# A change to a kernel

A Trainium2 kernel in raw Bass. Each change is traced through the code before it is run; then its result is given, and at the end why.

## The inputs

From the reference program:

~~~python
kernel_name = 'mk_conv_seq_d2_conv_nhwc384_r4_8acd6d'
~~~

The reference program's inputs, by name, type and shape:

~~~text
x: float32 [16, 16, 16, 96]
L0_conv_n1_g: float32 [96]
L0_conv_n1_b: float32 [96]
L0_conv_w_in: float32 [96, 192]
L0_conv_b_in: float32 [192]
L0_conv_k_conv: float32 [3, 3, 1, 192]
L0_conv_on_g: float32 [192]
L0_conv_on_b: float32 [192]
L0_conv_w_out: float32 [192, 96]
L0_conv_b_out: float32 [96]
L0_conv_n2_g: float32 [96]
L0_conv_n2_b: float32 [96]
L0_conv_w1: float32 [96, 384]
L0_conv_b1: float32 [384]
L0_conv_w2: float32 [384, 96]
L0_conv_b2: float32 [96]
L1_conv_norm1_scale: float32 [96]
L1_conv_norm1_bias: float32 [96]
L1_conv_Wu: float32 [96, 96]
L1_conv_bu: float32 [96]
L1_conv_Wg: float32 [96, 96]
L1_conv_bg: float32 [96]
L1_conv_A: float32 [96, 96]
L1_conv_norm2_scale: float32 [96]
L1_conv_norm2_bias: float32 [96]
L1_conv_mlp_w1: float32 [96, 384]
L1_conv_mlp_b1: float32 [384]
L1_conv_mlp_w2: float32 [384, 96]
L1_conv_mlp_b2: float32 [96]
~~~

## The kernel

This version passes the check below. Parts that the changes do not touch are left out, as marked.

~~~python
from contextlib import ExitStack
import concourse.bass as bass
from concourse import mybir
F32 = mybir.dt.float32
F32R = mybir.dt.float32r
ALU = mybir.AluOpType
ACT = mybir.ActivationFunctionType
IMAGES, SIDE, D = 16, 16, 96
INNER, HIDDEN, STEPS = 2 * D, 4 * D, 8
DECAY, GAIN = 0.6, 0.4
P = 128
TOKENS = SIDE * SIDE
TILES = IMAGES // 2
TILE = 2 * TOKENS
CHUNKS = TILE // P
HB = INNER - P
HJ = HIDDEN // P
ROW = SIDE + 1
IMG = ROW * ROW
LEAD = ROW + 1
TAPS = [(dy, dx) for dy in (-1, 0, 1) for dx in (-1, 0, 1)]
EPS0, EPS1 = 1e-5, 1e-6
COLS = (["n1_g", "n1_b", "b_inA", "b_inB"] + [f"kA{t}" for t in range(9)] + [f"kB{t}" for t in range(9)]
# ... lines 24 to 27 left out
W1 = {"Wu": (0, 96), "Wg": (96, 192), "A": (192, 288), "m1": (288, 672), "m2": (672, 960)}
def tile_known(t):
    return not isinstance(t, int) or 0 <= t < TILES
def is_last(t):
    return isinstance(t, int) and t == TILES - 1
def wait(engine, sem, count):
    if not isinstance(count, int) or count > 0:
        engine.wait_ge(sem, count)
def build(nc, x, cols_d, rows_d, w0_d, w1_d, mix_d, ident_d, out):
    x_d = x.rearrange("(t i p) f -> t p i f", i=2, p=P)
    out_d = out.rearrange("(t i p) f -> t p i f", i=2, p=P)
    with ExitStack() as ctx:
        def sb(name, cols, dt=F32, rows=P):
            return ctx.enter_context(nc.sbuf_tensor(name, [rows, cols], dt))
        def sem(name):
            return ctx.enter_context(nc.semaphore(name))
        bank = [ctx.enter_context(nc.psum_tensor(f"bank{b}", [P, 512], F32)) for b in range(8)]
# ... lines 45 to 47 left out
        w1 = sb("w1", 960)
        mix = sb("mix", 2 * TOKENS)
        ident = sb("ident", P)
        ones = sb("ones", P)
        onbA, onbB = sb("onbA", P), sb("onbB", P)
        wi_f, w1_f, m1_f, w3_f = sb("wi_f", 384), sb("w1_f", 384), sb("m1_f", 384), sb("w3_f", 288)
        wi_h, w1_h, m1_h, w3_h = (sb(n, c, F32R) for n, c in (("wi_h", 384), ("w1_h", 384), ("m1_h", 384), ("w3_h", 288)))
        wi_l, w1_l, m1_l, w3_l = (sb(n, c, F32R) for n, c in (("wi_l", 384), ("w1_l", 384), ("m1_l", 384), ("w3_l", 288)))
        woA_f, woB_f = sb("woA_f", D), sb("woB_f", D)
        woA, woB0, woB1 = sb("woA", D), sb("woB0", D), sb("woB1", D)
        a_i, a_half, wuT = sb("a_i", D), sb("a_half", D), sb("wuT", D)
        bias = sb("bias", 16)
        brow = sb("brow", D)
        B = {n: bias[:, k:k + 1] for k, n in enumerate(
            ["inA", "inB", "b1_0", "b1_1", "b1_2", "m1_0", "m1_1", "m1_2", "u", "u_neg_half", "g_half", "v_half"])}
        def col(name, n=P):
            k = COLS.index(name)
            return cols[0:n, k:k + 1]
        x_all = sb("x_all", TILES * CHUNKS * D)
        st1, mv1, rs1, ng1 = sb("st1", 24), sb("mv1", 8), sb("rs1", 4), sb("ng1", 4)
        st2, mv2, rs2, ng2 = sb("st2", 24), sb("mv2", 8), sb("rs2", 4), sb("ng2", 4)
        stm, mvm, rsm = sb("stm", 24), sb("mvm", 8), sb("rsm", 4)
        st3, mv3, rs3 = sb("st3", 24), sb("mv3", 8), sb("rs3", 4)
        st4, mv4, rs4, ng4 = sb("st4", 24), sb("mv4", 8), sb("rs4", 4), sb("ng4", 4)
# ... lines 72 to 76 left out
        SPAN_A, SPAN_B = LEAD + 2 * IMG + LEAD, LEAD + IMG + LEAD
        pA, pB = sb("pA", SPAN_A), sb("pB", SPAN_B)
        cA, cB = sb("cA", (2 * SIDE + 1) * SIDE), sb("cB", TOKENS)
        local = sb("local", 2 * 2 * INNER)
        mixed = sb("mixed", 2 * 2 * INNER)
        mcA, mcB = sb("mcA", TILE), sb("mcB", TOKENS)
        xb, x2 = sb("xb", CHUNKS * D), sb("x2", CHUNKS * D)
        hid = sb("hid", HJ * TILE)
        th, nu, vh, q, h8 = (sb(n, TILE) for n in ("th", "nu", "vh", "q", "h8"))
        x4, x4b, y = sb("x4", CHUNKS * D), sb("x4b", CHUNKS * D), sb("y", CHUNKS * D)
        hid1 = sb("hid1", HJ * TILE)
        s = {n: sem(n) for n in (
            "cols_loaded", "ident_loaded", "rows_loaded", "w0_loaded", "w0_loaded2", "mix_loaded", "w1_loaded", "ones_set", "pads_zero", "prep", "prep_psum",
            "x_loaded", "bn1_step", "mv1_ready", "ln1_step", "xn1_ready", "trx_done", "x1_split", "x1_lo",
            "p_psum", "p_ready", "tap0_done", "conv_step", "cT_done", "local_ready", "mix_done", "mixed_ready",
            "bnm_step", "mvm_ready", "lnm_step", "mtr_done", "mc_ready", "wout_done", "xb_ready", "x2_ready",
            "bn2_step", "mv2_ready", "ln2_step", "xn2_ready", "x2b_ready", "tr2_done", "x2_split", "x2_lo",
            "hid_psum", "gelu_done", "w2_done", "x3_ready",
            "bn3_step", "mv3_ready", "ln3_step", "xn3_ready", "tr3_done", "x3_split", "x3_lo", "ugv_psum",
            "ugv_ready", "bits_set", "seeded", "step_done", "q_ready", "h8_ready", "trh_done", "x4_ready",
            "bn4_step", "mv4_ready", "ln4_step", "xn4_ready", "x4b_ready", "tr4_done", "x4_split", "x4_lo",
            "hid1_psum", "gelu1_done", "m2_done", "y_ready", "y_stored")}
        block = ctx.enter_context(nc.Block())
        def x_tile(t):
            return x_all[:, bass.ts(t, CHUNKS * D)]
        def half(h):
            return slice(h * TOKENS, (h + 1) * TOKENS)
        def rec(k, h):
            return bank[REC_BANK[2 * h + k % 2]][0:D, 0:TOKENS]
# ... lines 106 to 119 left out
        def vgu_bank(t):
            return (2, 3, T_BANK) if isinstance(t, int) and t == 0 else M1_BANK
        def tap_views(k):
            dy, dx = TAPS[k]
            at = LEAD + dy * ROW + dx
            shifted = (pA[:, at:at + (2 * SIDE + 1) * ROW], pB[:, at:at + SIDE * ROW])
            return [(acc[:, :].rearrange("c (r w) -> c r w", w=SIDE),
                     src.rearrange("c (r w) -> c r w", w=ROW)[:, :, 0:SIDE])
                    for acc, src in zip((cA, cB), shifted)]
        @block.sync
        def _(sp):
            sp.dma_start(x_tile(0).rearrange("p (i f) -> p i f", i=2), x_d[0]).then_inc(s["x_loaded"], 16)
            sp.dma_start(w0[:, 0:W0_EARLY], w0_d[:, 0:W0_EARLY]).then_inc(s["w0_loaded"], 16)
            sp.dma_start(w0[:, W0_EARLY:], w0_d[:, W0_EARLY:]).then_inc(s["w0_loaded2"], 16)
            def load_x(t):
                sp.wait_ge(s["x_loaded"], 16 * t)
                sp.dma_start(x_tile(t).rearrange("p (i f) -> p i f", i=2), x_d[t]).then_inc(s["x_loaded"], 16)
            load_x(1)
            sp.dma_start(mix[:, :].rearrange("p (k n) -> p k n", k=2),
                         mix_d.rearrange("(k p) n -> p k n", p=P)).then_inc(s["mix_loaded"], 16)
            load_x(2)
            sp.dma_start(w1[:, :], w1_d).then_inc(s["w1_loaded"], 16)
            for t in range(3, TILES):
                load_x(t)
# ... lines 144 to 149 left out
        def _(pool):
            pool.memset(ones[:, :], 1.0).then_inc(s["ones_set"], 1)
            for constant, value in ((power, -0.5), (minus, -1.0), (eps0, EPS0), (eps1, EPS1)):
                pool.memset(constant[:, :], value).then_inc(s["ones_set"], 1)
            for zeroed in (pA, pB, woB0, woB1):
                pool.memset(zeroed[:, :], 0.0).then_inc(s["pads_zero"], 1)
            pool.wait_ge(s["ones_set"], 5)
            def split_low(lo, v, hi):
                return pool.tensor_tensor(lo[0:D, :], v[0:D, :], hi[0:D, :].bitcast(F32), ALU.subtract)
            def inverse_std(rs, mv, eps, step, done):
                pool.tensor_tensor(rs[:, :], mv[:, 1:8:2], eps[:, :], ALU.add).then_inc(step, 1)
                pool.wait_ge(step, done + 1)
                pool.tensor_tensor(rs[:, :], rs[:, :], power[:, :], ALU.pow).then_inc(step, 1)
            def minus_mean(ng, mv, step):
                pool.tensor_tensor(ng[:, :], mv[:, 0:8:2], minus[:, :], ALU.mult).then_inc(step, 1)
            def normalize(xn, v, ng, rs, ready):
                for k in range(CHUNKS):
                    pool.tensor_scalar(xn[:, k * D:(k + 1) * D], v[:, k * D:(k + 1) * D], ng[:, k:k + 1],
                                       rs[:, k:k + 1], ALU.add, ALU.mult).then_inc(ready, 1)
            def add_row(res, v, row, ready):
                pool.tensor_tensor(res.rearrange("p (k c) -> p k c", c=D),
                                   v.rearrange("p (k c) -> p k c", c=D),
                                   row.unsqueeze(1).broadcast_to([P, CHUNKS, D]), ALU.add).then_inc(ready, 1)
            def body0(i):
                n, f, c, m, g = i + 2, i + 1, i, i - 1, i - 2
                if tile_known(f):
                    pool.wait_ge(s["x1_split"], 2 * f + 2)
                    wait(pool, s["p_psum"], 2 * f)
                    split_low(xl1, xc1, xh1).then_inc(s["x1_lo"], 1)
                if tile_known(g):
                    add_row(x_tile(g), x2[:, :], rows[:, D:2 * D], s["x2b_ready"])
                if tile_known(n):
                    pool.wait_ge(s["mv1_ready"], 4 * n + 4)
                    wait(pool, s["xn1_ready"], 4 * n)
                    minus_mean(ng1, mv1, s["ln1_step"])
                    inverse_std(rs1, mv1, eps0, s["ln1_step"], 4 * n + 1)
                    pool.wait_ge(s["ln1_step"], 4 * n + 3)
                    pool.tensor_tensor(ng1[:, :], ng1[:, :], rs1[:, :], ALU.mult).then_inc(s["ln1_step"], 1)
                if tile_known(g):
                    pool.wait_ge(s["x2_split"], 2 * g + 2)
                    wait(pool, s["hid_psum"], 3 * g)
                    split_low(xl2, xc2, xh2).then_inc(s["x2_lo"], 1)
                if tile_known(m):
                    pool.wait_ge(s["mvm_ready"], 4 * m + 4)
                    inverse_std(rsm, mvm, eps0, s["lnm_step"], 2 * m)
                    pool.wait_ge(s["mv2_ready"], 4 * m + 4)
                    minus_mean(ng2, mv2, s["ln2_step"])
                    inverse_std(rs2, mv2, eps0, s["ln2_step"], 3 * m + 1)
                    wait(pool, s["tr2_done"], m)
                    pool.wait_ge(s["ln2_step"], 3 * m + 3)
                if tile_known(c):
                    pool.wait_ge(s["x_loaded"], 16 * c + 16)
                    if isinstance(i, int) and i == 0:
                        pool.wait_ge(s["prep"], PREP_BROW)
                    wait(pool, s["x2_ready"], 4 * c)
                    add_row(xb[:, :], x_tile(c), brow[:, :], s["xb_ready"])
                if tile_known(m):
                    normalize(xn2, x2, ng2, rs2, s["xn2_ready"])
            def ln3_std(n):
                if tile_known(n):
                    pool.wait_ge(s["mv3_ready"], 4 * n + 4)
                    wait(pool, s["xn3_ready"], 4 * n)
                    inverse_std(rs3, mv3, eps1, s["ln3_step"], 2 * n)
            def ln3_low(f):
                if tile_known(f):
                    pool.wait_ge(s["x3_split"], 2 * f + 2)
                    wait(pool, s["ugv_psum"], 3 * f)
                    split_low(xl3, xc3, xh3).then_inc(s["x3_lo"], 1)
            def head(i):
                if i == TILES - 2:
                    ln3_std(0)
                if i == TILES - 1:
                    ln3_low(0)
                    ln3_std(1)
            def turn():
                body0(TILES + 1)
                ln3_low(1)
                ln3_std(2)
# ... lines 228 to 242 left out
            run(pool, body0, body1, turn, head)
        @block.scalar
        def _(act):
            act.dma_start(cols[:, :], cols_d).then_inc(s["cols_loaded"], 16)
            act.dma_start(ident[:, :], ident_d).then_inc(s["ident_loaded"], 16)
            act.dma_start(rows[:, :], rows_d.broadcast_to([P, 3 * D])).then_inc(s["rows_loaded"], 16)
            def split_high(xc, xh, src, done):
                act.activation(xc, src, ACT.Copy).then_inc(done, 1)
                act.activation(xh, src, ACT.Copy).then_inc(done, 1)
            def gelu0(g, banks):
                wait(act, s["w2_done"], g)
                for j in range(HJ):
                    act.wait_ge(s["hid_psum"], 3 * g + j + 1)
                    act.activation(hid[:, j * TILE:(j + 1) * TILE], bank[banks[j]][:, :], ACT.Gelu,
                                   bias=B[f"b1_{j}"]).then_inc(s["gelu_done"], 1)
            def split3(f):
                if tile_known(f):
                    act.wait_ge(s["tr3_done"], f + 1)
                    wait(act, s["x3_lo"], f)
                    wait(act, s["ugv_psum"], 3 * f)
                    split_high(xc3[0:D, :], xh3[0:D, :], bank[T_BANK][0:D, :], s["x3_split"])
            def normalize1(n):
                if not tile_known(n):
                    return
                act.wait_ge(s["ln1_step"], 4 * n + 4)
                act.wait_ge(s["x_loaded"], 16 * n + 16)
                wait(act, s["trx_done"], n)
                xt = x_tile(n)
                for k in range(CHUNKS):
                    act.activation(xn1[:, k * D:(k + 1) * D], xt[:, k * D:(k + 1) * D], ACT.Identity,
                                   bias=ng1[:, k:k + 1], scale=rs1[:, k:k + 1]).then_inc(s["xn1_ready"], 1)
            def padded_images(f):
                if not tile_known(f):
                    return
                act.wait_ge(s["p_psum"], 2 * f + 2)
                if isinstance(f, int) and f == 0:
                    act.wait_ge(s["pads_zero"], 4)
                    act.wait_ge(s["prep"], PREP_BIAS0)
                padded = (pA[:, LEAD:LEAD + 2 * IMG].rearrange("c (i r w) -> c i r w", i=2, w=ROW),
                          pB[:, LEAD:LEAD + IMG].rearrange("c (i r w) -> c i r w", i=1, w=ROW))
                for grp, psum in enumerate((bank[2][:, :], bank[3][:, 0:TOKENS])):
                    wait(act, s["conv_step"], 16 * f + grp - 1)
                    act.activation(padded[grp][:, :, 0:SIDE, 0:SIDE],
                                   psum.rearrange("c (i r w) -> c i r w", r=SIDE, w=SIDE),
                                   ACT.Identity, bias=B[("inA", "inB")[grp]]).then_inc(s["p_ready"], 1)
                for grp, (acc, src) in enumerate(tap_views(0)):
                    wait(act, s["cT_done"], 2 * f + grp - 1)
                    act.wait_ge(s["p_ready"], 2 * f + 1 + grp)
                    act.activation(acc, src, ACT.Copy, scale=col(("kA0", "kB0")[grp]))\
                       .then_inc(s["tap0_done"], 1)
            def body0(i):
                n, f, m, g = i + 2, i + 1, i - 1, i - 2
                if tile_known(m):
                    for k in range(2):
                        if k == 0:
                            act.wait_ge(s["cT_done"], 2 * m + 2)
                            wait(act, s["mix_done"], 2 * m)
                        act.activation(local[:, k * 384:(k + 1) * 384], bank[4 + k][:, 0:384],
                                       ACT.Copy).then_inc(s["local_ready"], 1)
                if isinstance(i, int) and i == TILES:
                    split3(0)
                if tile_known(f):
                    act.wait_ge(s["trx_done"], f + 1)
                    wait(act, s["x1_lo"], f)
                    wait(act, s["p_psum"], 2 * f)
                    split_high(xc1[0:D, :].rearrange("c (i p a) -> c i a p", i=2, a=2),
                               xh1[0:D, :].rearrange("c (i p a) -> c i a p", i=2, a=2),
                               bank[0][0:D, :].rearrange("c (i a p) -> c i a p", i=2, a=2), s["x1_split"])
                if tile_known(m):
                    wait(act, s["mtr_done"], m)
                    wait(act, s["mvm_ready"], 4 * m)
                    for a in range(2):
                        act.wait_ge(s["mix_done"], 2 * m + a + 1)
                        act.activation(mixed[:, a * 384:(a + 1) * 384], bank[4 + a][:, 0:384],
                                       ACT.Copy).then_inc(s["mixed_ready"], 1)
                if tile_known(g):
                    act.wait_ge(s["tr2_done"], g + 1)
                    wait(act, s["x2_lo"], g)
                    wait(act, s["hid_psum"], 3 * g)
                    split_high(xc2[0:D, :], xh2[0:D, :], bank[1][0:D, :], s["x2_split"])
                if tile_known(m):
                    act.wait_ge(s["mtr_done"], m + 1)
                    wait(act, s["wout_done"], m)
                    act.activation(mcA[:, :], bank[4][:, :], ACT.Copy).then_inc(s["mc_ready"], 1)
                    act.activation(mcB[:, :], bank[5][:, 0:TOKENS], ACT.Copy).then_inc(s["mc_ready"], 1)
                first_w_in = isinstance(i, int) and i == -1
                if first_w_in:
                    padded_images(f)
                else:
                    normalize1(n)
                if isinstance(i, int) and i == TILES:
                    evac_ugv(0)
                    for k in range(2):
                        act.wait_ge(s["bits_set"], 2 * k + 2)
                        seed(0, k)
                if tile_known(g) and not is_last(g):
                    gelu0(g, (6, 7, 6))
                if not first_w_in:
                    padded_images(f)
                else:
                    normalize1(n)
            def evac_ugv(c):
                v_bank, g_bank, u_bank = vgu_bank(c)
                act.wait_ge(s["ugv_psum"], 3 * c + 1)
                wait(act, s["seeded"], 14 * c)
                act.activation(vh[0:D, :], bank[v_bank][0:D, :], ACT.Identity,
                               bias=B["v_half"][0:D]).then_inc(s["ugv_ready"], 1)
                act.wait_ge(s["ugv_psum"], 3 * c + 2)
                wait(act, s["q_ready"], QS * c)
                act.activation(th[0:D, :], bank[g_bank][0:D, :], ACT.Tanh, bias=B["g_half"][0:D],
                               scale=0.5).then_inc(s["ugv_ready"], 1)
                act.wait_ge(s["ugv_psum"], 3 * c + 3)
                wait(act, s["h8_ready"], c)
                act.activation(nu[0:D, :], bank[u_bank][0:D, :], ACT.Identity, bias=B["u_neg_half"][0:D],
                               scale=-0.5).then_inc(s["ugv_ready"], 1)
                act.wait_ge(s["ugv_ready"], 3 * c + 1)
            def seed(c, k):
                if tile_known(c):
                    for h in range(2):
                        if k != 1:
                            wait(act, s["q_ready"], QS * c + (2 * k - 2 + h if k else h - 1))
                        act.activation(rec(k, h), vh[0:D, half(h)], ACT.Copy).then_inc(s["seeded"], 1)
            def turn():
                seed(0, 2)
                seed(0, 3)
                body0(TILES + 1)
                seed(0, 4)
                split3(1)
                seed(0, 5)
                seed(0, 6)
                gelu0(TILES - 1, M1_BANK)
                act.preload_act_table(ACT.Gelu_apprx_tanh)
            def body1(i):
                f, c, m, g = i + 1, i, i - 1, i - 2
                def gelu(j):
                    if tile_known(g):
                        if j == 0:
                            wait(act, s["m2_done"], g)
                        act.wait_ge(s["hid1_psum"], 3 * g + j + 1)
                        act.activation(hid1[:, j * TILE:(j + 1) * TILE], bank[M1_BANK[j]][:, :],
                                       ACT.Gelu_apprx_tanh, bias=B[f"m1_{j}"]).then_inc(s["gelu1_done"], 1)
# ... lines 384 to 404 left out
        def _(dve):
            def stats(st, mv, chunk, step, ready, t, between):
                for k in range(CHUNKS):
                    dve.bn_stats(st[:, 6 * k:6 * k + 6], chunk(k)).then_inc(step, 1)
                between(0)
                dve.wait_ge(step, 4 * t + 4)
                between(1)
                for k in range(CHUNKS):
                    dve.bn_aggr(mv[:, 2 * k:2 * k + 2], st[:, 6 * k:6 * k + 6]).then_inc(ready, 1)
            count = [0]
            def prep(instruction):
                count[0] += 1
                instruction.then_inc(s["prep"], 1)
                return count[0]
            def prep_now():
                return count[0]
            def split_weight(v, hi, lo, width, done):
                dve.wait_ge(s["prep"], done)
                high = prep(dve.tensor_copy(hi[0:D, 0:width], v[0:D, 0:width]))
                dve.wait_ge(s["prep"], high)
                return prep(dve.tensor_tensor(lo[0:D, 0:width], v[0:D, 0:width],
                                              hi[0:D, 0:width].bitcast(F32), ALU.subtract))
            def w0s(name, n=P):
                return w0[0:n, W0[name][0]:W0[name][1]]
            def w1s(name, n=P):
                return w1[0:n, W1[name][0]:W1[name][1]]
            def scaled(res, v, factor, scale2=None):
                return prep(dve.tensor_scalar(res, v, factor, scale2, ALU.mult, ALU.bypass if scale2 is None else ALU.mult))
            def setup_w_in():
                dve.wait_ge(s["cols_loaded"], 16)
                dve.wait_ge(s["w0_loaded"], 16)
                done = scaled(wi_f[0:D, :], w0s("w_in", D), col("n1_g", D))
                done = split_weight(wi_f, wi_h, wi_l, 384, done)
                assert done == PREP_WIN
            def setup0():
                dve.wait_ge(s["ones_set"], 1)
                scaled(onbA[:, :], ones[:, :], col("on_bA"))
                scaled(onbB[:, :], ones[:, :], col("on_bB"))
                scaled(woA_f[:, :], w0s("w_outA"), col("on_gA"))
                done = scaled(woB_f[:, :], w0s("w_outB"), col("on_gB"))
                assert done == PREP_WOUT
                dve.wait_ge(s["prep_psum"], 1)
                for k, name in enumerate(("inA", "inB", "b1_0", "b1_1", "b1_2")):
                    done = prep(dve.tensor_tensor(B[name], bank[4][:, k:k + 1],
                                                  col({"inA": "b_inA", "inB": "b_inB"}.get(name, name)), ALU.add))
                assert done == PREP_BIAS0
                dve.wait_ge(s["prep_psum"], 2)
                dve.wait_ge(s["rows_loaded"], 16)
                done = prep(dve.tensor_tensor(brow[:, :], bank[5][:, 0:D], rows[:, 0:D], ALU.add))
                assert done == PREP_BROW
                dve.wait_ge(s["prep_psum"], 3)
                dve.wait_ge(s["pads_zero"], 4)
                for res, v, lo, hi in ((woA, woA_f, 0, P), (woB0, woB_f, 0, HB), (woB1, woB_f, HB, P)):
                    done = prep(dve.scalar_tensor_tensor(out=res[lo:hi, :], in0=bank[6][lo:hi, 0:D],
# ... lines 459 to 464 left out
            def setup1():
                dve.wait_ge(s["w1_loaded"], 16)
                prep(dve.tensor_tensor(a_i[0:D, :], w1s("A", D), ident[0:D, 0:D], ALU.subtract))
                done = scaled(a_half[0:D, :], w1s("A", D), 0.5)
                dve.wait_ge(s["prep_psum"], 4)
                done = prep(dve.tensor_copy(wuT[0:D, :], bank[7][0:D, 0:D]))
                assert done == PREP_WUT
                dve.wait_ge(s["prep_psum"], 5)
                bu = prep(dve.tensor_tensor(B["u"][0:D], bank[6][0:D, 0:1], col("bu", D), ALU.add))
                assert bu == PREP_BU
                prep(dve.tensor_tensor(B["g_half"][0:D], bank[6][0:D, 1:2], col("bg", D), ALU.add))
                for j in range(HJ):
                    prep(dve.tensor_tensor(B[f"m1_{j}"], bank[6][:, 2 + j:3 + j], col(f"m1_{j}"), ALU.add))
                assert prep_now() == PREP_BG + HJ
            def setup2():
                dve.wait_ge(s["prep"], PREP_BG)
                scaled(B["u_neg_half"][0:D], B["u"][0:D], -0.5)
                scaled(B["g_half"][0:D], B["g_half"][0:D], 0.5)
                scaled(w3_f[0:D, 0:2 * D], w1[0:D, 0:2 * D], col("s3", D))
                dve.wait_ge(s["prep_psum"], 6)
                done = scaled(w3_f[0:D, 2 * D:3 * D], bank[7][0:D, P:P + D], col("s3", D), 0.5)
                split_weight(w3_f, w3_h, w3_l, 3 * D, done)
                scaled(B["v_half"][0:D], bank[7][0:D, 2 * P:2 * P + 1], 0.5)
                done = scaled(m1_f[0:D, :], w1s("m1", D), col("s4", D))
                done = split_weight(m1_f, m1_h, m1_l, 384, done)
                assert done == PREP_ALL
            def residual3(e, psum):
                dve.wait_ge(s["x2b_ready"], e + 1)
                dve.wait_ge(s["w2_done"], e + 1)
                dve.tensor_tensor(x_tile(e), psum[:, 0:384], x_tile(e), ALU.add).then_inc(s["x3_ready"], 1)
            def normalize(xn, v, mv, rs, ready):
                for k in range(CHUNKS):
                    dve.tensor_scalar(xn[:, k * D:(k + 1) * D], v[:, k * D:(k + 1) * D],
                                      mv[:, 2 * k:2 * k + 1], rs[:, k:k + 1],
                                      ALU.subtract, ALU.mult).then_inc(ready, 1)
            def ln3_stats(n, between=lambda h: None):
                dve.wait_ge(s["x3_ready"], n + 1)
                wait(dve, s["ln3_step"], 2 * n)
                wait(dve, s["xn3_ready"], 4 * n)
                xt = x_tile(n)
                stats(st3, mv3, lambda k: xt[:, k * D:(k + 1) * D], s["bn3_step"], s["mv3_ready"], n, between)
            def ln3_normalize(n):
                if tile_known(n):
                    dve.wait_ge(s["ln3_step"], 2 * n + 2)
                    wait(dve, s["tr3_done"], n)
                    normalize(xn3, x_tile(n), mv3, rs3, s["xn3_ready"])
            def head(i):
                if i == TILES - 2:
                    ln3_stats(0)
                if i == TILES - 1:
                    ln3_normalize(0)
                    ln3_stats(1)
            def body0(i):
                n, c, m, e = i + 2, i, i - 1, i - 3
                def tap(k, groups=(0, 1)):
                    if not tile_known(c):
                        return
                    for grp in groups:
                        acc, src = tap_views(k)[grp]
                        if k == 1:
                            dve.wait_ge(s["tap0_done"], 2 * c + 1 + grp)
                        else:
                            dve.wait_ge(s["conv_step"], 16 * c + 2 * k - 3 + grp)
                        dve.scalar_tensor_tensor(out=acc, in0=src, scalar=col(f"k{'AB'[grp]}{k}"), in1=acc,
                                                 op0=ALU.mult, op1=ALU.add).then_inc(s["conv_step"], 1)
                if isinstance(i, int) and i == -1:
                    setup_w_in()
                if isinstance(i, int) and i == 2:
                    setup2()
                if tile_known(n):
                    dve.wait_ge(s["x_loaded"], 16 * n + 16)
                    wait(dve, s["ln1_step"], 4 * n)
                    xt = x_tile(n)
                    stats(st1, mv1, lambda k: xt[:, k * D:(k + 1) * D], s["bn1_step"], s["mv1_ready"], n,
                          between=lambda grp: tap(1, [grp]))
                else:
                    tap(1)
                if isinstance(i, int) and i == -1:
# ... lines 543 to 561 left out
                if tile_known(m):
# ... lines 563 to 567 left out
                    for k in range(CHUNKS):
                        dve.scalar_tensor_tensor(out=x2[:, k * D:(k + 1) * D], in0=bank[1][:, k * D:(k + 1) * D],
                                                 scalar=rsm[:, k:k + 1], in1=xb[:, k * D:(k + 1) * D],
                                                 op0=ALU.mult, op1=ALU.add).then_inc(s["x2_ready"], 1)
                    tap(8, [0])
                    wait(dve, s["ln2_step"], 3 * m)
# ... lines 574 to 578 left out
            def step(c, k, halves=(0, 1)):
                if tile_known(c):
                    for h in halves:
                        dve.wait_ge(s["step_done"], 14 * c + 2 * k + h + 1)
                        dve.scalar_tensor_tensor(out=q[0:D, half(h)], in0=th[0:D, half(h)], scalar=1.0,
                                                 in1=rec(k, h), op0=ALU.add, op1=ALU.mult)\
                           .then_inc(s["q_ready"], 1)
            def first_q(c):
                dve.wait_ge(s["ugv_ready"], 3 * c + 3)
                dve.scalar_tensor_tensor(out=q[0:D, :], in0=th[0:D, :], scalar=1.0, in1=nu[0:D, :],
                                         op0=ALU.add, op1=ALU.mult).then_inc(s["q_ready"], 1)
            def last_h(c):
                wait(dve, s["trh_done"], c)
                dve.wait_ge(s["q_ready"], QS * c + QS)
                dve.scalar_tensor_tensor(out=h8[0:D, :], in0=nu[0:D, :], scalar=-2.0, in1=q[0:D, :],
                                         op0=ALU.mult, op1=ALU.add).then_inc(s["h8_ready"], 1)
            def turn():
                first_q(0)
                for k in range(3):
                    step(0, k)
                residual3(TILES - 2, bank[7])
                step(0, 3)
                step(0, 4)
                ln3_stats(2, between=lambda h: step(0, 5, [h]))
                step(0, 6)
                last_h(0)
                residual3(TILES - 1, bank[T_BANK])
                ln3_normalize(2)
# ... lines 607 to 649 left out
        def _(pe):
            def wc0(name, lo=0, hi=None, n=P):
                a, b = W0[name]
                return w0[0:n, a + lo:b if hi is None else a + hi]
            def wc1(name, lo=0, hi=None, n=P):
                a, b = W1[name]
                return w1[0:n, a + lo:b if hi is None else a + hi]
            def setup_bias():
                pe.wait_ge(s["cols_loaded"], 16)
                pe.wait_ge(s["w0_loaded"], 16)
                pe.matmul(bank[4][:, 0:1], wc0("w_in", 0, 128, D), col("n1_b", D), start=True, stop=True)
                pe.matmul(bank[4][:, 1:2], wc0("w_in", 128, 256, D), col("n1_b", D), start=True, stop=False)
                pe.matmul(bank[4][:, 1:2], wc0("w_in", 256, 384, D), col("n1_b", D), start=False, stop=True)
                pe.wait_ge(s["w0_loaded2"], 16)
                for j in range(HJ):
                    last = pe.matmul(bank[4][:, 2 + j:3 + j], wc0("w1", j * P, (j + 1) * P, D), col("n2_b", D),
                                     start=True, stop=True)
                last.then_inc(s["prep_psum"], 1)
            def setup_w_out():
                pe.wait_ge(s["prep"], PREP_WOUT)
                pe.matmul(bank[5][:, 0:D], onbA[:, :], wc0("w_outA"), start=True, stop=False)
                pe.matmul(bank[5][:, 0:D], onbB[0:HB, :], wc0("w_outB", n=HB), start=False, stop=True)\
                  .then_inc(s["prep_psum"], 1)
                pe.matmul(bank[6][:, 0:D], ones[:, :], woA_f[:, :], start=True, stop=False)
                pe.matmul(bank[6][:, 0:D], ones[0:HB, :], woB_f[0:HB, :], start=False, stop=True)\
                  .then_inc(s["prep_psum"], 1)
            def setup1():
                pe.wait_ge(s["w1_loaded"], 16)
                pe.transpose(bank[7][0:D, 0:D], wc1("Wu", n=D), ident[0:D, 0:D]).then_inc(s["prep_psum"], 1)
                pe.matmul(bank[6][0:D, 0:1], wc1("Wu", n=D), col("c3", D), start=True, stop=True)
                pe.matmul(bank[6][0:D, 1:2], wc1("Wg", n=D), col("c3", D), start=True, stop=True)
                for j in range(HJ):
                    last = pe.matmul(bank[6][:, 2 + j:3 + j], wc1("m1", j * P, (j + 1) * P, D), col("c4", D),
                                     start=True, stop=True)
                last.then_inc(s["prep_psum"], 1)
            def setup2():
                pe.wait_ge(s["prep"], PREP_BU)
                pe.matmul(bank[7][0:D, P:P + D], wuT[0:D, :], a_i[0:D, :], start=True, stop=True)
                pe.matmul(bank[7][0:D, 2 * P:2 * P + 1], a_i[0:D, :], B["u"][0:D], start=True, stop=True)\
                  .then_inc(s["prep_psum"], 1)
            def transposes(dst, src, done):
                for k in range(CHUNKS):
                    last = pe.transpose(dst[0:D, k * P:(k + 1) * P], src[:, k * D:(k + 1) * D], ident[:, :])
                last.then_inc(done, 1)
            def three_passes(dst, wh, wl, xh, xl, first=True, last=True):
                pe.matmul(dst, wh, xh, start=first, stop=False)
                pe.matmul(dst, wh, xl, start=False, stop=False)
                return pe.matmul(dst, wl, xh, start=False, stop=last)
            def mlp1(g, j, psum):
                if j == 0:
                    pe.wait_ge(s["x2_lo"], g + 1)
                    pe.wait_ge(s["x2_split"], 2 * g + 2)
                    wait(pe, s["gelu_done"], 3 * g)
                w = slice(P * j, P * (j + 1))
                three_passes(psum[:, :], w1_h[0:D, w], w1_l[0:D, w], xh2[0:D, :], xl2[0:D, :])\
                    .then_inc(s["hid_psum"], 1)
            def mlp2(e, j, psum):
                pe.wait_ge(s["gelu_done"], 3 * e + max(j + 1, 2))
                for k in range(CHUNKS):
                    last = pe.matmul(psum[:, k * D:(k + 1) * D],
                                     hid[:, j * TILE + k * P:j * TILE + (k + 1) * P],
                                     wc0("w2", j * D, (j + 1) * D), start=(j == 0 and k == 0),
                                     stop=(j == HJ - 1), skip_group_check=True)
                if j == HJ - 1:
                    last.then_inc(s["w2_done"], 1)
            def ln3_transposes(f):
                pe.wait_ge(s["xn3_ready"], 4 * f + 4)
                if isinstance(f, int) and f == 1:
                    pe.wait_ge(s["ugv_ready"], 3)
                else:
                    wait(pe, s["x4_ready"], f - 1)
                transposes(bank[T_BANK], xn3, s["tr3_done"])
            def ugv(f, k):
                if k == 0:
                    pe.wait_ge(s["x3_lo"], f + 1)
                    pe.wait_ge(s["x3_split"], 2 * f + 2)
                    if isinstance(f, int) and f == 0:
                        pe.wait_ge(s["p_ready"], 2 * TILES)
                    else:
                        wait(pe, s["y_ready"], f - 2)
                w = slice((2, 1, 0)[k] * D, ((2, 1, 0)[k] + 1) * D)
                three_passes(bank[vgu_bank(f)[k]][0:D, :], w3_h[0:D, w], w3_l[0:D, w],
                             xh3[0:D, :], xl3[0:D, :]).then_inc(s["ugv_psum"], 1)
            def ln2_transposes(g):
                pe.wait_ge(s["xn2_ready"], 4 * g + 4)
                pe.wait_ge(s["x2_ready"], 4 * g + 4)
                transposes(bank[1], xn2, s["tr2_done"])
            def set_bits():
                for k in range(2):
                    if k == 0:
                        pe.wait_ge(s["mc_ready"], 2 * TILES)
                    else:
                        pe.wait_ge(s["ugv_ready"], 2)
                    for h in range(2):
                        pe.matmul(rec(k, h), a_half[0:D, :], xc1[0:D, half(h)], start=True, stop=True)\
                          .then_inc(s["bits_set"], 1)
            def rec_step(c, k):
                if tile_known(c):
                    for h in range(2):
                        pe.wait_ge(s["seeded"], 14 * c + 2 * k + h + 1)
                        pe.wait_ge(s["q_ready"], QS * c + max(2 * k + h, 1))
                        pe.matmul(rec(k, h), a_half[0:D, :], q[0:D, half(h)], start=False, stop=True,
                                  skip_group_check=True).then_inc(s["step_done"], 1)
            def body0(i):
# ... lines 754 to 784 left out
                if tile_known(m):
                    pe.wait_ge(s["local_ready"], 2 * m + 2)
                    if isinstance(i, int) and i == 1:
                        pe.wait_ge(s["mix_loaded"], 16)
                    for a in range(2):
                        for k in range(2):
# ... lines 791 to 812 left out
                if tile_known(f):
                    pe.wait_ge(s["x1_lo"], f + 1)
                    pe.wait_ge(s["x1_split"], 2 * f + 2)
                    if isinstance(i, int) and i == -1:
                        pe.wait_ge(s["prep"], PREP_WIN)
                    wait(pe, s["p_ready"], 2 * f)
                    three_passes(bank[2][:, :], wi_h[0:D, 0:P], wi_l[0:D, 0:P], xh1[0:D, :], xl1[0:D, :])\
# ... lines 820 to 832 left out
                                  start=True, stop=False)
                        last = pe.matmul(bank[1][:, k * D:(k + 1) * D], mcB[:, a * P:(a + 1) * P],
                                         (woB0, woB1)[im][:, :], start=False, stop=True)
                    last.then_inc(s["wout_done"], 1)
                if isinstance(i, int) and i == TILES:
                    set_bits()
                if tile_known(g) and not is_last(g):
                    if isinstance(i, int) and i == 2:
                        pe.wait_ge(s["prep"], PREP_ALL)
                    mlp1(g, 0, bank[6])
                    wait(pe, s["x3_ready"], g)
                    mlp1(g, 1, bank[7])
                    pe.wait_ge(s["gelu_done"], 3 * g + 1)
                    mlp1(g, 2, bank[6])
            def turn():
                last = TILES - 1
                rec_step(0, 0)
                mlp2(last - 1, 0, bank[7])
                rec_step(0, 1)
# ... lines 852 to 867 left out
                for k in range(3):
                    ugv(1, k)
            def ln4_transposes(m):
                pe.wait_ge(s["xn4_ready"], 4 * m + 4)
                pe.wait_ge(s["x4_ready"], m + 1)
                if tile_known(m + 2):
                    pe.wait_ge(s["x3_split"], 2 * (m + 2) + 2)
                transposes(bank[T_BANK], xn4, s["tr4_done"])
            def body1(i):
                f, c, m, g = i + 1, i, i - 1, i - 2
                def m1(j):
                    if tile_known(g):
                        if j == 0:
                            pe.wait_ge(s["x4_lo"], g + 1)
                            pe.wait_ge(s["x4_split"], 2 * g + 2)
                        if tile_known(c):
                            pe.wait_ge(s["ugv_ready"], 3 * c + j + 1)
                        elif j == 0:
                            pe.wait_ge(s["y_ready"], g)
                        w = slice(P * j, P * (j + 1))
                        three_passes(bank[M1_BANK[j]][:, :], m1_h[0:D, w], m1_l[0:D, w], xh4[0:D, :], xl4[0:D, :])\
                            .then_inc(s["hid1_psum"], 1)
                def m2(j):
                    if tile_known(g):
                        pe.wait_ge(s["gelu1_done"], 3 * g + j + 1)
                        for k in range(CHUNKS):
                            last = pe.matmul(bank[V_BANK][:, k * D:(k + 1) * D],
                                             hid1[:, j * TILE + k * P:j * TILE + (k + 1) * P],
                                             wc1("m2", j * D, (j + 1) * D), start=(j == 0 and k == 0),
                                             stop=(j == HJ - 1), skip_group_check=True)
                        if j == HJ - 1:
                            last.then_inc(s["m2_done"], 1)
# ... lines 900 to 907 left out
                                            ident[0:D, 0:D])
                    last.then_inc(s["trh_done"], 1)
                m1(0)
                m1(1)
                rec_step(c, 0)
                m1(2)
                rec_step(c, 1)
                if tile_known(f):
                    ln3_transposes(f)
                if is_last(m):
                    ln4_transposes(m)
                m2(0)
                rec_step(c, 2)
                m2(1)
                rec_step(c, 3)
                m2(2)
                rec_step(c, 4)
                if tile_known(m) and not is_last(m):
                    ln4_transposes(m)
                rec_step(c, 5)
                if tile_known(f):
                    ugv(f, 0)
                rec_step(c, 6)
                if tile_known(f):
                    ugv(f, 1)
                    ugv(f, 2)
            run(pe, body0, body1, turn)
QS = 2 * STEPS - 1
T_BANK = 0
V_BANK = 6
M1_BANK = (V_BANK, 7, 1)
REC_BANK = (4, 2, 5, 3)
PREP_WIN = 3
PREP_WOUT = 7
PREP_BIAS0 = 12
PREP_BROW = 13
PREP_WOC = 16
PREP_W1 = 19
PREP_WUT = 22
PREP_BU = 23
PREP_BG = 24
PREP_ALL = 37
VECTORS = {
    "n1_g": "L0_conv_n1_g", "n1_b": "L0_conv_n1_b", "n2_g": "L0_conv_n2_g", "n2_b": "L0_conv_n2_b",
    "s3": "L1_conv_norm1_scale", "c3": "L1_conv_norm1_bias", "bu": "L1_conv_bu", "bg": "L1_conv_bg",
    "s4": "L1_conv_norm2_scale", "c4": "L1_conv_norm2_bias"}
def kernel(**inputs):
    import numpy as np
    import concourse.bacc as bacc
    from concourse.bass_utils import run_bass_kernel_spmd
    a = {k: np.asarray(v) for k, v in inputs.items()}
    cols = np.zeros((P, len(COLS)), np.float32)
    def put(name, v):
        cols[:len(v), COLS.index(name)] = v
    def put_inner(name, v):
        k = {"k": lambda g: name.replace("?", g)}["k"]
        put(k("A"), v[:P])
        put(k("B"), np.concatenate([v[P:], v[P:]]))
    for name, source in VECTORS.items():
# ... lines 967 to 985 left out
    w1 = np.zeros((P, 960), np.float32)
# ... lines 987 to 999 left out
    args = [nc.dram_tensor(f"in_{n}", v.shape, F32, kind="ExternalInput").ap() for n, v in arrays.items()]
    out = nc.dram_tensor("out", (IMAGES * P, 2 * D), F32, kind="ExternalOutput").ap()
# ... lines 1002 to 1005 left out
~~~

## The check

Each version is built for the chip and then run in the instruction-level simulator with its race detector on. The run must end, and the outputs must be finite and agree with the reference within bounds. A version can fail by a data race, a semaphore race, a deadlock, NaN or inf, wrong values, a read of memory that it has not written, or a refusal by the build. The simulator fills memory that was never written with NaN and refuses most reads of bytes that still belong to an earlier tile.

## Change 1, to the kernel above

~~~diff
--- before.py
+++ after.py
@@ -55,11 +55,11 @@
         wi_l, w1_l, m1_l, w3_l = (sb(n, c, F32R) for n, c in (("wi_l", 384), ("w1_l", 384), ("m1_l", 384), ("w3_l", 288)))
         woA_f, woB_f = sb("woA_f", D), sb("woB_f", D)
         woA, woB0, woB1 = sb("woA", D), sb("woB0", D), sb("woB1", D)
-        a_i, a_half, wuT = sb("a_i", D), sb("a_half", D), sb("wuT", D)
+        a_i, a_half, wuT, wuai = sb("a_i", D), sb("a_half", D), sb("wuT", D), sb("wuai", D)
         bias = sb("bias", 16)
         brow = sb("brow", D)
         B = {n: bias[:, k:k + 1] for k, n in enumerate(
-            ["inA", "inB", "b1_0", "b1_1", "b1_2", "m1_0", "m1_1", "m1_2", "u", "u_neg_half", "g_half", "v_half"])}
+            ["inA", "inB", "b1_0", "b1_1", "b1_2", "m1_0", "m1_1", "m1_2", "u", "g", "u_neg_half", "g_half", "v_half"])}
         def col(name, n=P):
             k = COLS.index(name)
             return cols[0:n, k:k + 1]
@@ -86,7 +86,7 @@
         x4, x4b, y = sb("x4", CHUNKS * D), sb("x4b", CHUNKS * D), sb("y", CHUNKS * D)
         hid1 = sb("hid1", HJ * TILE)
         s = {n: sem(n) for n in (
-            "cols_loaded", "ident_loaded", "rows_loaded", "w0_loaded", "w0_loaded2", "mix_loaded", "w1_loaded", "ones_set", "pads_zero", "prep", "prep_psum",
+            "cols_loaded", "ident_loaded", "rows_loaded", "w0_loaded", "w0_loaded2", "mix_loaded", "w1_loaded", "ones_set", "pads_zero", "prep", "prep_psum", "prep_high", "prep_low",
             "x_loaded", "bn1_step", "mv1_ready", "ln1_step", "xn1_ready", "trx_done", "x1_split", "x1_lo",
             "p_psum", "p_ready", "tap0_done", "conv_step", "cT_done", "local_ready", "mix_done", "mixed_ready",
             "bnm_step", "mvm_ready", "lnm_step", "mtr_done", "mc_ready", "wout_done", "xb_ready", "x2_ready",
@@ -170,6 +170,11 @@
                 pool.tensor_tensor(res.rearrange("p (k c) -> p k c", c=D),
                                    v.rearrange("p (k c) -> p k c", c=D),
                                    row.unsqueeze(1).broadcast_to([P, CHUNKS, D]), ALU.add).then_inc(ready, 1)
+            def setup2():
+                for count, low, v, high in ((8, w3_l, w3_f, w3_h), (9, m1_l, m1_f, m1_h)):
+                    pool.wait_ge(s["prep_high"], count)
+                    pool.tensor_tensor(low[0:D, :], v[0:D, :], high[0:D, :].bitcast(F32), ALU.subtract)\
+                        .then_inc(s["prep_low"], 1)
             def body0(i):
                 n, f, c, m, g = i + 2, i + 1, i, i - 1, i - 2
                 if tile_known(f):
@@ -192,6 +197,8 @@
                 if tile_known(m):
                     pool.wait_ge(s["mvm_ready"], 4 * m + 4)
                     inverse_std(rsm, mvm, eps0, s["lnm_step"], 2 * m)
+                    if isinstance(i, int) and i == 1:
+                        setup2()
                     pool.wait_ge(s["mv2_ready"], 4 * m + 4)
                     minus_mean(ng2, mv2, s["ln2_step"])
                     inverse_std(rs2, mv2, eps0, s["ln2_step"], 3 * m + 1)
@@ -249,6 +256,25 @@
             def split_high(xc, xh, src, done):
                 act.activation(xc, src, ACT.Copy).then_inc(done, 1)
                 act.activation(xh, src, ACT.Copy).then_inc(done, 1)
+            def setup2():
+                act.wait_ge(s["prep"], PREP_BG)
+                for name, source, scale in (("u_neg_half", "u", -0.5), ("g_half", "g", 0.5)):
+                    act.activation(B[name][0:D], B[source][0:D], ACT.Copy, scale=scale).then_inc(s["prep_high"], 1)
+                act.wait_ge(s["w1_loaded"], 16)
+                act.wait_ge(s["prep_psum"], 6)
+                act.activation(B["v_half"][0:D], bank[7][0:D, 2 * P:2 * P + 1], ACT.Copy, scale=0.5)\
+                   .then_inc(s["prep_high"], 1)
+                act.activation(w3_f[0:D, 0:2 * D], w1[0:D, 0:2 * D], ACT.Copy, scale=col("s3", D))\
+                   .then_inc(s["prep_high"], 1)
+                act.activation(wuai[0:D, :], bank[7][0:D, P:P + D], ACT.Copy, scale=0.5).then_inc(s["prep_high"], 1)
+                act.activation(m1_f[0:D, :], w1[0:D, W1["m1"][0]:W1["m1"][1]], ACT.Copy, scale=col("s4", D))\
+                   .then_inc(s["prep_high"], 1)
+                act.wait_ge(s["prep_high"], 5)
+                act.activation(w3_f[0:D, 2 * D:3 * D], wuai[0:D, :], ACT.Copy, scale=col("s3", D))\
+                   .then_inc(s["prep_high"], 1)
+                act.wait_ge(s["prep_high"], 7)
+                act.activation(w3_h[0:D, :], w3_f[0:D, :], ACT.Copy).then_inc(s["prep_high"], 1)
+                act.activation(m1_h[0:D, :], m1_f[0:D, :], ACT.Copy).then_inc(s["prep_high"], 1)
             def gelu0(g, banks):
                 wait(act, s["w2_done"], g)
                 for j in range(HJ):
@@ -472,22 +498,10 @@
                 dve.wait_ge(s["prep_psum"], 5)
                 bu = prep(dve.tensor_tensor(B["u"][0:D], bank[6][0:D, 0:1], col("bu", D), ALU.add))
                 assert bu == PREP_BU
-                prep(dve.tensor_tensor(B["g_half"][0:D], bank[6][0:D, 1:2], col("bg", D), ALU.add))
+                prep(dve.tensor_tensor(B["g"][0:D], bank[6][0:D, 1:2], col("bg", D), ALU.add))
                 for j in range(HJ):
                     prep(dve.tensor_tensor(B[f"m1_{j}"], bank[6][:, 2 + j:3 + j], col(f"m1_{j}"), ALU.add))
-                assert prep_now() == PREP_BG + HJ
-            def setup2():
-                dve.wait_ge(s["prep"], PREP_BG)
-                scaled(B["u_neg_half"][0:D], B["u"][0:D], -0.5)
-                scaled(B["g_half"][0:D], B["g_half"][0:D], 0.5)
-                scaled(w3_f[0:D, 0:2 * D], w1[0:D, 0:2 * D], col("s3", D))
-                dve.wait_ge(s["prep_psum"], 6)
-                done = scaled(w3_f[0:D, 2 * D:3 * D], bank[7][0:D, P:P + D], col("s3", D), 0.5)
-                split_weight(w3_f, w3_h, w3_l, 3 * D, done)
-                scaled(B["v_half"][0:D], bank[7][0:D, 2 * P:2 * P + 1], 0.5)
-                done = scaled(m1_f[0:D, :], w1s("m1", D), col("s4", D))
-                done = split_weight(m1_f, m1_h, m1_l, 384, done)
-                assert done == PREP_ALL
+                assert prep_now() == PREP_ALL
             def residual3(e, psum):
                 dve.wait_ge(s["x2b_ready"], e + 1)
                 dve.wait_ge(s["w2_done"], e + 1)
@@ -529,8 +543,6 @@
                                                  op0=ALU.mult, op1=ALU.add).then_inc(s["conv_step"], 1)
                 if isinstance(i, int) and i == -1:
                     setup_w_in()
-                if isinstance(i, int) and i == 2:
-                    setup2()
                 if tile_known(n):
                     dve.wait_ge(s["x_loaded"], 16 * n + 16)
                     wait(dve, s["ln1_step"], 4 * n)
@@ -839,6 +851,8 @@
                 if tile_known(g) and not is_last(g):
                     if isinstance(i, int) and i == 2:
                         pe.wait_ge(s["prep"], PREP_ALL)
+                        pe.wait_ge(s["prep_high"], 9)
+                        pe.wait_ge(s["prep_low"], 2)
                     mlp1(g, 0, bank[6])
                     wait(pe, s["x3_ready"], g)
                     mlp1(g, 1, bank[7])
@@ -914,12 +928,12 @@
                 rec_step(c, 1)
                 if tile_known(f):
                     ln3_transposes(f)
-                if is_last(m):
-                    ln4_transposes(m)
                 m2(0)
                 rec_step(c, 2)
                 m2(1)
                 rec_step(c, 3)
+                if is_last(m):
+                    ln4_transposes(m)
                 m2(2)
                 rec_step(c, 4)
                 if tile_known(m) and not is_last(m):
@@ -946,7 +960,7 @@
 PREP_WUT = 22
 PREP_BU = 23
 PREP_BG = 24
-PREP_ALL = 37
+PREP_ALL = PREP_BG + HJ
 VECTORS = {
     "n1_g": "L0_conv_n1_g", "n1_b": "L0_conv_n1_b", "n2_g": "L0_conv_n2_g", "n2_b": "L0_conv_n2_b",
     "s3": "L1_conv_norm1_scale", "c3": "L1_conv_norm1_bias", "bu": "L1_conv_bu", "bg": "L1_conv_bg",
~~~

### Trace

1. Hunks in order.
- SBUF gains `wuai` [128, 96] F32. `B` gains a column `g`, so names after `u` shift by one column of `bias`.
- Semaphores `prep_high` and `prep_low` are added.
- Pool gains `setup2`: waits on `prep_high` 8 and 9, writes `w3_l` and `m1_l`, increments `prep_low`.
- Pool `body0` calls `setup2()` at i == 1, between `inverse_std(rsm, ...)` and the `mv2_ready` wait.
- Scalar gains a definition `setup2`: nine activations, each incrementing `prep_high`; reads bank 7, `w1`, `bias`; writes `bias`, `w3_f`, `wuai`, `m1_f`, `w3_h`, `m1_h`.
- Vector: the sum for `g_half` now lands in `B["g"]`, the vector `setup2` is removed, and the assertion compares with `PREP_ALL`.
- Vector `body0`: the call at i == 2 is removed.
- Tensor `body0` at i == 2: waits for `prep_high` 9 and `prep_low` 2 are added.
- Tensor `body1`: `ln4_transposes(m)` for the last m moves from before `m2(0)` to after `rec_step(c, 3)`.
- `PREP_ALL` becomes `PREP_BG + HJ`.

2. Space and names. `wuai` costs 96 * 4 = 384 bytes per partition, which is small growth. `bias` has 16 columns and `B` now has 13 names, so `v_half` sits at column 12, in bounds. `HJ` is defined at the top of the module as 384 // 128 = 3, before `PREP_ALL` is evaluated.

3. Does the `prep` count still agree? `bu` is 23 by its assertion, `g` makes 24, and the three `m1_j` sums make 25, 26 and 27. `PREP_ALL` = 24 + 3 = 27, so `assert prep_now() == PREP_ALL` holds. The old value also fits: from 27 the removed block made two bias steps (29), two for `w3_f` (31), two splits (33), `v_half` (34), `m1_f` (35) and two splits (37). The tensor wait on `PREP_ALL` is therefore reachable at 27.

4. What did the removed vector block provide? It wrote `u_neg_half`, `g_half`, `v_half`, `w3_f`, `w3_h`, `w3_l`, `m1_f`, `m1_h` and `m1_l`. In the new version the two low halves come from Pool and the rest from the scalar `setup2`. The waits removed with it were `prep` at `PREP_BG`, `prep_psum` at 6 and those inside `split_weight`; the scalar function restates the first two.

5. Are the scalar function's operands legal? It reads PSUM bank 7 and SBUF with a [96, 1] scale pointer, and all its outputs are in SBUF. The scalar engine may do all of that. Its internal waits count correctly: five increments before the `prep_high` wait for 5 (in fact six are issued), seven before the wait for 7, then 8 for `w3_h` and 9 for `m1_h`. As a body it is sound.

6. Where is that body issued? A definition emits no instruction. Pool has an explicit `if isinstance(i, int) and i == 1: setup2()` in its `body0`. For the scalar engine the candidates are its `body0`, `turn` and `body1`. Its printed `body0` runs through `local`, `split3(0)`, the x1 split, `mixed`, the x2 split, `mcA`/`mcB`, `padded_images`/`normalize1`, `evac_ugv` with `seed`, and `gelu0`. None of those calls `setup2`. `turn` holds `seed`, `body0`, `split3`, `gelu0` and the table preload, with no call either.

7. Could an unseen line hold the call? Lines 384 to 404 of the old text are left out: the end of the scalar `body1` and its `run` line. No hunk touches them. In the old version no `setup2` existed in the scalar block's scope; those of the vector and tensor blocks are local to other functions. A call in the unchanged lines would have raised a name error there, and the old version passes.

8. Could a hunk have gone missing? The offsets say not. After the hunk at new line 256 the running shift is 7 + 19 = 26, and the next hunk is old 472, new 498, a shift of exactly 26. No line was inserted between them, which covers the whole remaining scalar block. The scalar `setup2` is therefore dead code.

9. Who else increments `prep_high`? The only `.then_inc(s["prep_high"], 1)` lines are inside that dead function. The semaphore stays at 0 for the whole run.

10. Follow Pool. For i = -2, -1 and 0, `tile_known(m)` is false for m = -3, -2 and -1, so nothing new is issued. At i = 1, m = 0: `mvm_ready` reaches 4, `inverse_std` raises `lnm_step` to 2, then `setup2()` issues `pool.wait_ge(s["prep_high"], 8)`. The value is 0 and nothing raises it. Pool stops here.

11. Follow the others. Pool never issues `normalize(xn2, ...)` for m = 0, so `xn2_ready` stays at 0. The tensor `ln2_transposes(0)` waits for `xn2_ready` 4 and never signals `tr2_done`. The scalar engine at i = 2, g = 0 waits in `act.wait_ge(s["tr2_done"], g + 1)` for ever. Even past that, the tensor engine would stop at `pe.wait_ge(s["prep_high"], 9)`. Pool's later `ln1_step` increments are missing too, so scalar `normalize1` of later tiles starves.

12. Does anything fail before that? Vector writes of `B["g"]` follow the `prep_psum` 5 wait and touch a fresh column of `bias`. The unissued scalar reads cannot race. Uninitialised `w3_h` and `m1_h` are read only after Pool's waits for `prep_high` 8 and 9 and after the tensor waits of step 11, so no NaN read is reached. The unused function gives the build nothing to refuse.

13. The moved `ln4_transposes` runs only at the last m in `body1`, after the turn. Its waits on `xn4_ready` and `x4_ready` depend partly on left-out lines, and execution never gets that far.

14. Weighing: the operands, counts and space close, while the missing call is certain on every schedule. The forecast is a hang, first at Pool's wait for `prep_high` 8 in trip i = 1, with tensor, scalar and vector starving behind it.

Verdict before the run: it deadlocks (chance of passing: 2 in 100).

### Result

The version deadlocked.

~~~text
DeadlockException: Deadlock detected!
simulate(): machine quiescent with 12 timeline(s) still parked — deadlock:
  The program has branches, so an instruction said to be still to come may never run.
  Core 0: PL is stuck at I-146 (TensorTensor, kernel.py:176): prep_high (Sem111) is 0 and must be >= 8. Nothing found on this core adds to it.
  Core 0: DVE is stuck at I-1397 (EventSemaphore, just before kernel.py:581): xb_ready (Sem135) is 1 and must be >= 2. PL I-157 (TensorTensor, kernel.py:170) would add 1, but comes 6 instructions after I-146, where PL is stuck; 4 more instructions would add to it.
  Core 0: PE is stuck at I-2374 (EventSemaphore, just before kernel.py:704): xn2_ready (Sem140) is 0 and must be >= 4. PL I-158 (TensorScalarPtr, kernel.py:167) would add 1, but comes 7 instructions after I-146, where PL is stuck; 23 more instructions would add to it.
~~~

## Trying a fix

Steps 6 to 10 already name this fault. PL at I-146 is the subtraction in Pool's `setup2`: `prep_high` is 0, must be 8, and nothing adds to it because the scalar `setup2` is never called. The repair supplies that call after trip 1's padded images.

~~~diff
--- before.py
+++ after.py
@@ -368,4 +368,6 @@
                 else:
                     normalize1(n)
+                if isinstance(i, int) and i == 1:
+                    setup2()
             def evac_ugv(c):
                 v_bank, g_bank, u_bank = vgu_bank(c)
~~~

The call issues all nine increments, so Pool's waits for 8 and 9 and the tensor wait for 9 can be met. DVE's wait for `xb_ready` 2 lies behind tile 2's first taps, so the scalar engine finished trip 1 with Pool parked. `prep_psum` 6 likely comes early enough, though its call is left out. The moved `ln4_transposes` is the remaining risk, since the scalar order in `body1` is partly hidden. A pass is likely. Chance of passing: 84 in 100.

The patched version passed the check.

The pass confirms that the call closes the hang and that the scalar waits, `prep_psum` 6 included, are met in trip 1. It is a cure: the nine activations now write the values that the waits on `prep_high` guard. No part of the change is given up, though Pool's `setup2` cannot finish before the scalar engine's trip 1 images. The moved `ln4_transposes` passed with the rest but was not tested alone; the patched version was not run on a chip.

## Why change 1 failed

The deciding rule comes from the code: a wait for a count needs increments that some engine really issues. Before the change, the vector `setup2` was called at `i == 2` and counted its own steps in `prep`, and the tensor engine's wait for the old `PREP_ALL` covered all of them. A chip would hang too (not run), since the Trainium skill's page on debugging hangs lists unsatisfiable semaphore waits among the usual causes.

The trace in hindsight. The forecast was right. Steps 6 to 9 decided it and hold, and step 10 placed the stop where the message has it. Step 11's claim that the scalar engine stays in the wait for `tr2_done` is not confirmed, because the printed message does not show where that engine stands. Step 7 relies on the left-out end of the scalar block and step 10 on the left-out `run`; the result settles both doubts. The moved `ln4_transposes`, left open in step 13, was not reached in the deadlock; the patched version ran with it in place and passed.

To carry over. When a change moves work to another engine as a new helper function, look for the call in that engine's own program as well as the definition, and for every wait on a new semaphore find increments up to its count that are really issued and do not themselves depend on what follows the wait.
